# # Expert weight pieces moved to an even three-and-three schedule, with the output-projection trip reordered on ScalarE, VectorE and PE

A Trainium2 kernel in raw Bass, reviewed for correctness before it was run.

## The reference

~~~python
import numpy as np
import jax
import jax.numpy as jnp
def _softmax(x, axis=-1):
    return jax.nn.softmax(x, axis=axis)
def _gelu(x):
    return jax.nn.gelu(x, approximate=True)
def _silu(x):
    return jax.nn.silu(x)
def _sigmoid(x):
    return jax.nn.sigmoid(x)
def _layernorm(x, axis=-1, eps=1e-05):
    m = jnp.mean(x, axis=axis, keepdims=True)
    v = jnp.var(x, axis=axis, keepdims=True)
    return (x - m) / jnp.sqrt(v + eps)
def _scatter_add(tgt, idx, src, axis=0):
    return tgt.at[idx].add(src)
def _segment_sum(src, seg, n):
    return jax.ops.segment_sum(src, seg, n)
kernel_name = 'mk_prb_d1_jaxref_r2_31404b'
def setup_inputs(seed: int=0):
    np.random.seed(seed)
    _w = jnp.asarray
    def _L0_attn_setup():
        import jax, jax.numpy as jnp
        import numpy as np
        D_MODEL = 1024
        NHEAD = 16
        LN_EPS = 1e-05
        key = jax.random.key(seed)
        ks = jax.random.split(key, 6)
        scale = 1.0 / np.sqrt(D_MODEL)
        return {'x': jax.random.normal(ks[0], (4, 2048, D_MODEL), dtype=jnp.float32), 'Wq': jax.random.normal(ks[1], (D_MODEL, D_MODEL), dtype=jnp.float32) * scale, 'Wv': jax.random.normal(ks[2], (D_MODEL, D_MODEL), dtype=jnp.float32) * scale, 'Wg': jax.random.normal(ks[3], (D_MODEL, D_MODEL), dtype=jnp.float32) * scale, 'Wo': jax.random.normal(ks[4], (D_MODEL, D_MODEL), dtype=jnp.float32) * scale, 'beta': jnp.full((NHEAD,), -0.2, dtype=jnp.float32), 'ln_g': jnp.ones((D_MODEL,), dtype=jnp.float32), 'ln_b': jnp.zeros((D_MODEL,), dtype=jnp.float32)}
    _L0_attn_in = _L0_attn_setup()
    def _L0_ffn_setup():
        import jax, jax.numpy as jnp
        import numpy as np
        B, S, D = (1, 512, 1024)
        E, K, F = (64, 8, 384)
        C = 128
        def _moe(x, router_w, w1, v1, w2):
            T = x.shape[0]
            logits = x @ router_w.T
            probs = jax.nn.softmax(logits, axis=-1)
            wts, idx = jax.lax.top_k(probs, K)
            wts = wts / jnp.sum(wts, axis=-1, keepdims=True)
            R = T * K
            e_flat = idx.reshape(-1)
            tok = jnp.arange(R) // K
            order = jnp.argsort(e_flat)
            e_s, tok_s = (e_flat[order], tok[order])
            w_s = wts.reshape(-1)[order]
            counts = jnp.bincount(e_flat, length=E)
            starts = jnp.cumsum(counts) - counts
            pos = jnp.arange(R) - starts[e_s]
            valid = pos < C
            pos_c = jnp.minimum(pos, C - 1)
            xg = jnp.zeros((E, C, D), x.dtype).at[e_s, pos_c].add(jnp.where(valid[:, None], x[tok_s], 0.0))
            h = jax.nn.silu(jnp.einsum('ecd,efd->ecf', xg, w1)) * jnp.einsum('ecd,efd->ecf', xg, v1)
            y = jnp.einsum('ecf,efd->ecd', h, w2)
            yr = y[e_s, pos_c] * jnp.where(valid, w_s, 0.0)[:, None]
            return jnp.zeros((T, D), x.dtype).at[tok_s].add(yr)
        key = jax.random.key(seed)
        k0, k1, k2, k3, k4 = jax.random.split(key, 5)
        return {'hidden_states': jax.random.normal(k0, (B, S, D), jnp.float32), 'router_w': jax.random.normal(k1, (E, D), jnp.float32) * 0.02, 'w1': jax.random.normal(k2, (E, F, D), jnp.float32) * 0.02, 'v1': jax.random.normal(k3, (E, F, D), jnp.float32) * 0.02, 'w2': jax.random.normal(k4, (E, F, D), jnp.float32) * 0.02}
    _L0_ffn_in = _L0_ffn_setup()
    _d = {'L0_attn_x': _L0_attn_in['x'], 'L0_attn_Wq': _L0_attn_in['Wq'], 'L0_attn_Wv': _L0_attn_in['Wv'], 'L0_attn_Wg': _L0_attn_in['Wg'], 'L0_attn_Wo': _L0_attn_in['Wo'], 'L0_attn_beta': _L0_attn_in['beta'], 'L0_attn_ln_g': _L0_attn_in['ln_g'], 'L0_attn_ln_b': _L0_attn_in['ln_b'], 'L0_ffn_router_w': _L0_ffn_in['router_w'], 'L0_ffn_w1': _L0_ffn_in['w1'], 'L0_ffn_v1': _L0_ffn_in['v1'], 'L0_ffn_w2': _L0_ffn_in['w2']}
    _x0 = _d['L0_attn_x']
    _d['L0_attn_x'] = jax.random.normal(jax.random.fold_in(jax.random.key(seed), 1), (4, 1024, 1024), dtype=_x0.dtype)
    del _x0
    return _d
def reference(L0_attn_x, L0_attn_Wq, L0_attn_Wv, L0_attn_Wg, L0_attn_Wo, L0_attn_beta, L0_attn_ln_g, L0_attn_ln_b, L0_ffn_router_w, L0_ffn_w1, L0_ffn_v1, L0_ffn_w2):
    def _L0_attn_ref(x, Wq, Wv, Wg, Wo, beta, ln_g, ln_b):
        import jax, jax.numpy as jnp
        import numpy as np
        D_MODEL = 1024
        NHEAD = 16
        LN_EPS = 1e-05
        B, S, D = x.shape
        H = NHEAD
        Dh = D // H
        q = (x @ Wq).reshape(B, S, H, Dh)
        v = (x @ Wv).reshape(B, S, H, Dh)
        lam = jax.nn.sigmoid(beta)[None, :, None]
        v_t = jnp.moveaxis(v, 1, 0)
        def step(prev, vt):
            new = lam * prev + vt
            return (new, new)
        _, rest = jax.lax.scan(step, v_t[0], v_t[1:])
        states = jnp.concatenate([v_t[:1], rest], axis=0)
        states = jnp.moveaxis(states, 0, 1)
        y = (q * states).reshape(B, S, D)
        mu = jnp.mean(y, axis=-1, keepdims=True)
        var = jnp.var(y, axis=-1, keepdims=True)
        y = (y - mu) * jax.lax.rsqrt(var + LN_EPS) * ln_g + ln_b
        gate = jax.nn.silu(x @ Wg)
        y = y * gate
        return y @ Wo
    def _L0_ffn_ref(hidden_states, router_w, w1, v1, w2):
        import jax, jax.numpy as jnp
        import numpy as np
        B, S, D = (1, 512, 1024)
        E, K, F = (64, 8, 384)
        C = 128
        def _moe(x, router_w, w1, v1, w2):
            T = x.shape[0]
            logits = x @ router_w.T
            probs = jax.nn.softmax(logits, axis=-1)
            wts, idx = jax.lax.top_k(probs, K)
            wts = wts / jnp.sum(wts, axis=-1, keepdims=True)
            R = T * K
            e_flat = idx.reshape(-1)
            tok = jnp.arange(R) // K
            order = jnp.argsort(e_flat)
            e_s, tok_s = (e_flat[order], tok[order])
            w_s = wts.reshape(-1)[order]
            counts = jnp.bincount(e_flat, length=E)
            starts = jnp.cumsum(counts) - counts
            pos = jnp.arange(R) - starts[e_s]
            valid = pos < C
            pos_c = jnp.minimum(pos, C - 1)
            xg = jnp.zeros((E, C, D), x.dtype).at[e_s, pos_c].add(jnp.where(valid[:, None], x[tok_s], 0.0))
            h = jax.nn.silu(jnp.einsum('ecd,efd->ecf', xg, w1)) * jnp.einsum('ecd,efd->ecf', xg, v1)
            y = jnp.einsum('ecf,efd->ecd', h, w2)
            yr = y[e_s, pos_c] * jnp.where(valid, w_s, 0.0)[:, None]
            return jnp.zeros((T, D), x.dtype).at[tok_s].add(yr)
        b, s, d = hidden_states.shape
        x = hidden_states.transpose(1, 0, 2).reshape(s * b, d)
        out = _moe(x, router_w, w1, v1, w2)
        return out.reshape(s, b, d).transpose(1, 0, 2)
    x = L0_attn_x
    xn = _layernorm(x, axis=-1)
    x = x + _L0_attn_ref(xn, L0_attn_Wq, L0_attn_Wv, L0_attn_Wg, L0_attn_Wo, L0_attn_beta, L0_attn_ln_g, L0_attn_ln_b) + _L0_ffn_ref(xn, L0_ffn_router_w, L0_ffn_w1, L0_ffn_v1, L0_ffn_w2)
    return x
_drawn_inputs = setup_inputs
def setup_inputs(seed=0):
    import zlib
    import numpy as np
    out = dict(_drawn_inputs(seed))
    spreads = {'L0_attn_beta': (-0.20000000298023224, 0.6),
     'L0_attn_ln_g': (1.0, 0.2),
     'L0_attn_ln_b': (0.0, 0.1)}
    factors = {'L0_ffn_router_w': 3.898, 'L0_ffn_w1': 3.554, 'L0_ffn_v1': 3.427, 'L0_ffn_w2': 3.444}
    for name, (base, spread) in spreads.items():
        noise = np.random.default_rng([zlib.crc32(name.encode()), seed]).standard_normal(out[name].shape)
        drawn = base * np.exp(spread * noise) if base else spread * noise
        out[name] = jnp.asarray(drawn.astype(out[name].dtype))
    for name, factor in factors.items():
        out[name] = (out[name] * factor).astype(out[name].dtype)
    return out
~~~

## The kernel before

This version passed the check below.

Parts that the change does not touch are left out, as marked.

~~~python
from contextlib import ExitStack
import numpy as np
import concourse.bass as bass
from concourse import mybir
F32 = mybir.dt.float32
F32R = mybir.dt.float32r
I32 = mybir.dt.int32
ALU = mybir.AluOpType
ACT = mybir.ActivationFunctionType
AX_X = mybir.AxisListType.X
P = 128
TB = 512
NT = TB // P
SLOTS = 128
TOPK = 8
SEL = 64
EPB = 9
PIECES = 6
NEG = -3.0e38
EPS = 1e-5
def build(nc, x, proj_w, ew, router, lam_in, g_in, b_in, out, batches, seq, experts):
    D = x.shape[1]
    KC = D // P
    FF = ew.shape[3] * 4 // (KC * 2)
    FC = FF // P
    NTOK = batches * seq
    NB = NTOK // TB
    assert seq == 2 * TB and KC == 8 and experts == (NB - 1) * EPB + 1 and experts <= SEL
    PW = ew.shape[3]
    PK = KC // 4
    assert PW == PK * 2 * FF == FC * (D // 2)
    XW = D + SEL
    HT = 2 * TB * batches
    NPJ = 4 * KC
    RN = 1.0 / D
    ctx = ExitStack()
    with ctx:
        sem_of = {}
        def sem(name):
            sem_of[name] = ctx.enter_context(nc.semaphore(name))
# ... lines 41 to 43 left out
        slab = ctx.enter_context(nc.sbuf_tensor("slab", [P, slab_bytes // 4], F32))
# ... lines 45 to 71 left out
        yb = place("yb", [P, KC, TB], F32)
        z_lo = place("z_lo", [P, KC, TB], F32R, at_y)
        at_g = top[0]
        gb = place("gb", [P, KC, TB], F32)
        z_hi = place("z_hi", [P, KC, TB], F32R, at_g)
        pw_raw = place("pw_raw", [P, 2, KC, P], F32)
        pw_hi = place("pw_hi", [P, 2, KC, P], F32R)
# ... lines 79 to 134 left out
        psX = ctx.enter_context(nc.psum_tensor("psX", [P, 2, TB], F32))
        psH = ctx.enter_context(nc.psum_tensor("psH", [P, 2, TB], F32))
        psY = ctx.enter_context(nc.psum_tensor("psY", [P, 2, TB], F32))
        psA = ctx.enter_context(nc.psum_tensor("psA", [P, 2, TB], F32))
        chunks = lambda ps: ps[:, :, :].rearrange("p a (b c) -> p (a b) c", c=P)
        scratch = nc.dram_tensor("xn_scratch", (NTOK, XW), F32).ap()
# ... lines 141 to 174 left out
        s_pwhi, s_pwlo = sem("s_pwhi"), sem("s_pwlo")
        s_pj = sem("s_pj")
        s_vq = sem("s_vq")
        s_go = sem("s_go")
# ... lines 179 to 216 left out
        N_PAR = 4
        TKS = 7
        CS = 7
# ... lines 220 to 227 left out
        def phases(eng, block):
            block(0, None, False)
            with eng.Fori(1, NB - 1) as j:
                block(j, EPB * (j - 1), False)
            block(NB - 1, EPB * (NB - 2), True)
        def each_qvg(eng, body):
            with eng.Fori(0, KC // 2) as mm:
                body(mm)
        def each_out(eng, last, body):
            if last:
                with eng.Fori(0, KC // 2 - 2) as mm:
                    body(mm, True, True)
                body(KC // 2 - 2, False, True)
                body(KC // 2 - 1, False, False)
            else:
                with eng.Fori(0, KC // 2) as mm:
                    body(mm, True, True)
        def row_of(pp, h, s):
            return (NB - 1 - h) * TB + s * P - pp * (2 * TB)
# ... lines 247 to 251 left out
        def _(sp):
# ... lines 253 to 287 left out
                    reload(0)
                copy_x(2 * pp)
                store_w(0)
                if more:
                    reload(1)
                copy_x(2 * pp + 1)
                store_w(1)
            def load_proj(slot, row, n_prev=None):
                if n_prev is not None:
                    sp.wait_ge(s_pwlo, n_prev)
                sp.dma_start(pw_raw[:, slot, :, :].rearrange("p k c -> p (k c)"),
                             proj_w[row, :, :]).then_inc(s_pw[slot], 16)
            def load_piece(e, c, n_prev=None):
                if n_prev is not None:
                    sp.wait_ge(s_ewlo, n_prev)
                sp.dma_start(ew_raw[:, c % 3, :], ew[e, c, :, :]).then_inc(s_ew[c % 3], 16)
            def load_rest(e):
                load_piece(e, 4, PIECES * e + 2)
                load_piece(e, 5, PIECES * e + 3)
            def load_first(e):
                for c in range(4):
                    load_piece(e, c, PIECES * e - 2 + c)
            load_proj(0, 0)
            load_proj(1, 1)
            with sp.Fori(0, NB // 2 - 1) as pp:
                router_pair(pp, True)
            router_pair(NB // 2 - 1, False)
            load_proj(0, 2, 1)
            load_proj(1, 3, 2)
            def run(j, e0, last):
                with_e = e0 is not None
                def qvg(mm):
                    for a in range(2, 6):
                        load_proj(a % 2, 6 * mm + a + 2, n1(j, mm, a) + 1)
                    if with_e:
                        load_rest(e0 + mm + 1)
                    for a in range(6, 8):
                        load_proj(a % 2, 6 * mm + a + 2, n1(j, mm, a) + 1)
# ... lines 326 to 328 left out
                if with_e:
                    load_rest(e0 + 5)
                    load_first(e0 + 6)
                else:
                    sp.wait_ge(s_l1, SLOTS // 8)
                    sp.dma_start(l2[:, SLOTS:2 * SLOTS], l1[SEL:2 * SEL, :]).then_inc(s_l2, 16)
                def outp(mm, loads, splits):
                    if not last:
                        sp.wait_ge(s_xT, 4 * j + mm + 1)
                        sp.dma_start(xn[:, :], scratch[bass.ds((j + 1) * TB + mm * P, P), 0:D]
                                     ).then_inc(s_xnl, 16)
                    if with_e:
                        load_rest(e0 + 6 + mm)
                    for w in range(2, 4):
                        if loads:
                            load_proj(w % 2, 3 * KC + 2 * mm + w + 2, n2(j, mm, w) + 1)
                    if with_e and splits:
                        load_first(e0 + 7 + mm)
                each_out(sp, last, outp)
                if not with_e:
                    sp.wait_ge(s_ix, 5)
                    for u in range(8):
                        sp.wait_ge(s_xst[u], 16 * (NB // 2))
                    for c in range(3):
                        load_piece(0, c)
                    load_piece(0, 3, 1)
                    load_rest(0)
                    load_first(1)
            phases(sp, run)
        @block.gpsimd
        def _(pool):
            pool.sem_inc(s_sum, 1)
            pool.sem_inc(s_otf, 1)
            pool.sem_inc(s_ysf, 1)
            pool.memset(ident[:, :], 0.0).then_inc(s_const, 1)
            for h in range(2):
                pool.wait_ge(s_const, h + 1)
                pool.iota(key_iota[h * SEL:(h + 1) * SEL, :], pattern=[[-1, HT // 2]],
                          base=HT - h * (HT // 2), channel_multiplier=0).then_inc(s_const, 1)
            pool.wait_ge(s_const, 3)
            pool.affine_select(out=ident[:, :], in_=ident[:, :], compare_op=ALU.not_equal, fill=1.0, base=0,
                               pattern=[[-1, P]], channel_multiplier=1).then_inc(s_const, 1)
            pool.wait_ge(s_const, 4)
# ... lines 372 to 400 left out
            def run(j, e0, last):
                with_e = e0 is not None
                if with_e:
                    wait_alone(pool, s_smm, j)
# ... lines 405 to 419 left out
                for m in range(KC):
                    if with_e and m == KC // 2:
                        scatter(e0 + 4)
                    pool.wait_ge(s_zhi, KC * j + m + 1)
                    pool.tensor_tensor(z_lo[:, m, :], yb[:, m, :], z_hi[:, m, :].bitcast(F32),
                                       ALU.subtract).then_inc(s_zlo, 1)
                if not with_e:
                    pool.wait_ge(s_x0, 16 * NB)
                def outp(mm, loads, splits):
                    if with_e:
                        gather_next(e0 + 5 + mm)
# ... lines 431 to 437 left out
                each_out(pool, last, outp)
                if not with_e:
                    pool.wait_ge(s_ix, 5)
                    pool.wait_ge(s_wst, 16 * NB * NT)
# ... lines 442 to 447 left out
        def _(act):
# ... lines 449 to 455 left out
            def normalize(pp, h):
                act.wait_ge(s_nm, 2 * pp + h + 1)
                for s in range(NT):
                    u = NT * h + s
                    act.activation(xt[:, u, :], xt[:, u, :], ACT.Identity, bias=nmr[:, s:s + 1],
                                   scale=rs[:, s:s + 1]).then_inc(s_xn, 1)
            def router_block(pp, h, more=True):
                q = 2 * pp + h
                dst = (z_hi, xT_hi)[h]
                for s in range(NT):
                    act.wait_ge(s_pT, NT * q + s + 1)
# ... lines 467 to 470 left out
                act.wait_ge(s_rt, q + 1)
                act.activation(lgT[:, :], psA[0:SEL, 0, :], ACT.Copy).then_inc(s_lgT, 1)
                act.wait_ge(s_shf, q + 1)
                act.activation(ex[:, :, :], shf[:, :, :], ACT.Exp).then_inc(s_ex, 1)
# ... lines 475 to 480 left out
            def proj_hi(n, slot, hf, used):
                act.wait_ge(s_pw[slot], 16 * (hf + 1))
                if used is not None:
                    act.wait_ge(s_pj, used)
                act.activation(pw_hi[:, slot, :, :], pw_raw[:, slot, :, :], ACT.Copy).then_inc(s_pwhi, 1)
            def piece_hi(e, c, used=True):
                act.wait_ge(s_ew[c % 3], 16 * (2 * e + c // 3 + 1))
                if used:
                    act.wait_ge(s_ewu, PIECES * e + c - 2)
                act.activation(ew_hi[:, c % 3, :], ew_raw[:, c % 3, :], ACT.Copy).then_inc(s_ewhi, 1)
            def silu_h(e):
                act.wait_ge(s_ewu, PIECES * e + 4)
                act.activation(sh[:, :], psH[:, 0, 0:FF], ACT.Silu).then_inc(s_si, 1)
            def hT_hi_of(e):
                act.wait_ge(s_hT, e + 1)
                act.activation(hT_hi[:, :, :].rearrange("p f c -> p (f c)"), psX[:, 0, 0:FF],
                               ACT.Copy).then_inc(s_hhi, 1)
            def y_out(e, part=None):
                if part != 1:
                    act.wait_ge(s_w, e + 1)
                    act.wait_ge(s_ysf, e + 1)
                for h in range(2) if part is None else (part,):
                    wait_alone(act, s_ewu, PIECES * e + 5 + h)
                    o = act.activation(ys[:, h * TB:(h + 1) * TB], psY[:, h, :], ACT.Copy,
                                       scale=w_tab[:, bass.ds(e, 1)])
                if part != 0:
                    o.then_inc(s_ys, 1)
            def gT_hi_of(e):
                wait_alone(act, s_g, 16 * (e + 1))
                act.activation(w_tab[:, bass.ds(e, 1)], xg[:, bass.ds(e + D, 1)], ACT.Copy).then_inc(s_w, 1)
                act.wait_ge(s_gT, e + 1)
                act.activation(gT_hi[:, :, :], chunks(psX), ACT.Copy).then_inc(s_ghi, 1)
            def hidden_part(e, c0=3, nxt=True):
                for c in range(c0, PIECES):
                    piece_hi(e, c)
                silu_h(e)
                if nxt:
                    piece_hi(e + 1, 0)
            def square(j, mm, h):
                act.wait_ge(s_vq, 16 * j + 4 * mm + 2 * h + 3)
                act.wait_ge(s_sum, KC * j + 2 * mm + h + 1)
                act.activation(sq[:, :], yb[:, 2 * mm + h, :], ACT.Square).then_inc(s_sq, 1)
            def gate(j, mm, h):
                act.wait_ge(s_pj, n1(j, mm, 3 * h + 2) + 1)
                act.activation(gb[:, 2 * mm + h, :], psA[:, h, :], ACT.Silu).then_inc(s_go, 1)
            def rows6(j):
                act.wait_ge(s_tT, j + 1)
                act.activation(tok6T[:, :], psA[:, 1, :], ACT.Copy).then_inc(s_t6, 1)
            def z_his(j, i):
                for m in (2 * i, 2 * i + 1):
                    act.wait_ge(s_z, 2 * KC * j + 4 * i + 3 + m % 2)
                    act.activation(z_hi[:, m, :], yb[:, m, :], ACT.Copy).then_inc(s_zhi, 1)
            def out_copy(j, mm, w):
                act.wait_ge(s_pj, n2(j, mm, w) + 1)
                if w == 0:
                    act.wait_ge(s_otf, 4 * j + mm + 1)
                for t in (2 * w, 2 * w + 1):
                    o = act.activation(ot[:, t, :], psA[:, w, (t % 2) * 2 * P:(t % 2 + 1) * 2 * P], ACT.Copy,
                                       scale=col[:, 4, t:t + 1])
                o.then_inc(s_go, 1)
            for n in range(2):
                proj_hi(n, n, 0, None)
            def run(j, e0, last):
                with_e = e0 is not None
                def qvg(mm):
                    e = None if not with_e else e0 + mm
                    S = lambda a: proj_hi(None, a % 2, half1(j, mm, a), n1(j, mm, a) - 1)
                    S(2)
                    S(3)
                    if with_e:
                        hT_hi_of(e)
                    square(j, mm, 0)
                    gate(j, mm, 0)
                    S(4)
                    if with_e:
                        y_out(e)
                        piece_hi(e + 1, 1)
                        piece_hi(e + 1, 2)
                        gT_hi_of(e + 1)
                    S(5)
                    S(6)
                    square(j, mm, 1)
                    gate(j, mm, 1)
                    S(7)
                    if with_e:
                        hidden_part(e + 1)
                each_qvg(act, qvg)
                if with_e:
                    e = e0 + 4
                    hT_hi_of(e)
                    y_out(e, 0)
                rows6(j)
                if with_e:
                    y_out(e, 1)
                    gT_hi_of(e + 1)
                    piece_hi(e + 1, 1)
                z_his(j, 0)
                if with_e:
                    piece_hi(e + 1, 2)
                z_his(j, 1)
                if with_e:
                    piece_hi(e + 1, 3)
                z_his(j, 2)
                z_his(j, 3)
                if with_e:
                    hidden_part(e + 1, c0=4)
                def outp(mm, loads, splits):
                    e = None if not with_e else e0 + 5 + mm
                    if with_e:
                        hT_hi_of(e)
                    if not last:
                        act.wait_ge(s_xT, 4 * j + mm + 2)
                        act.activation(xT_hi[:, :, bass.ds(mm * P, P)], chunks(psH), ACT.Copy).then_inc(s_xhi, 1)
                    out_copy(j, mm, 0)
                    if with_e:
                        y_out(e)
                        piece_hi(e + 1, 1)
                        piece_hi(e + 1, 2)
                        gT_hi_of(e + 1)
                    if splits:
                        proj_hi(None, 0, half2(j, mm + 1), n2(j, mm, 1) + 1)
                        proj_hi(None, 1, half2(j, mm + 1), n2(j, mm, 1) + 1)
                    out_copy(j, mm, 1)
                    if with_e:
                        hidden_part(e + 1, nxt=splits)
                each_out(act, last, outp)
                if not with_e:
                    for c in range(3):
                        piece_hi(0, c, used=False)
                    gT_hi_of(0)
                    hidden_part(0)
            phases(act, run)
            hT_hi_of(experts - 1)
            y_out(experts - 1)
        @block.vector
        def _(dve):
            dve.sem_inc(s_vq, 1)
            dve.memset(r_hi[:, :, :].bitcast(F32), 0.0)
            dve.memset(r_lo[:, :, :].bitcast(F32), 0.0)
            dve.memset(carry[:, :], 0.0).then_inc(s_car, 1)
            dve.memset(idx[:, :], 0)
            dve.memset(ones[:, :], 1.0)
# ... lines 623 to 660 left out
            def lows(pp, h):
                dst, hi = ((z_lo, z_hi), (xT_lo, xT_hi))[h]
                for s in range(NT):
                    dve.wait_ge(s_phi, NT * (2 * pp + h) + s + 1)
                    c = slice(s * P, (s + 1) * P)
                    dve.tensor_tensor(dst[:, :, c], chunks((psX, psH)[s % 2]), hi[:, :, c].bitcast(F32),
                                      ALU.subtract).then_inc(s_plo, 1)
            def top8_of(pp, h):
                q = 2 * pp + h
                E = experts
                own = lambda i: dve.wait_ge(s_tk, TKS * q + i)
                dve.wait_ge(s_lt, q + 1)
                dve.tensor_copy(lg[:, :, :], psA[:, 1, 0:NT * SEL].rearrange("p (s e) -> p s e", e=SEL)
                                ).then_inc(s_tk, 1)
                wait_alone(dve, s_tk, TKS * q + 1)
# ... lines 676 to 716 left out
            with dve.Fori(0, NB // 2 - 1) as pp:
                pair(pp, True)
            pair(NB // 2 - 1, False)
            def extract(src, into, n, steps, copied):
                dve.max(top8[0:src.shape[0], :], src).then_inc(steps, 1)
                dve.wait_ge(steps, 2 * n + 1)
                dve.tensor_copy(into[:, bass.ds(n * 8, 8)], top8[0:src.shape[0], :]).then_inc(copied, 1)
                dve.match_replace(src, top8[0:src.shape[0], :], src, -1.0).then_inc(steps, 1)
                wait_alone(dve, steps, 2 * n + 2)
            def proj_lo(n, slot):
                dve.wait_ge(s_pwhi, n + 1)
                dve.tensor_tensor(pw_lo[:, slot, :, :], pw_raw[:, slot, :, :], pw_hi[:, slot, :, :].bitcast(F32),
                                  ALU.subtract).then_inc(s_pwlo, 1)
            def piece_lo(e, c):
                dve.wait_ge(s_ewhi, PIECES * e + c + 1)
                dve.tensor_tensor(ew_lo[:, c % 3, :], ew_raw[:, c % 3, :], ew_hi[:, c % 3, :].bitcast(F32),
                                  ALU.subtract).then_inc(s_ewlo, 1)
            def hidden(e):
                dve.wait_ge(s_si, e + 1)
                dve.tensor_tensor(hh[:, :], psH[:, 1, 0:FF], sh[:, :], ALU.mult).then_inc(s_hh, 1)
            def hidden_part(e, c0=3, nxt=True):
                for c in range(c0, PIECES):
                    piece_lo(e, c)
                hidden(e)
                if nxt:
                    piece_lo(e + 1, 0)
            def hT_lo_of(e):
                dve.wait_ge(s_hhi, e + 1)
                dve.tensor_tensor(hT_lo[:, :, :].rearrange("p f c -> p (f c)"), psX[:, 0, 0:FF],
                                  hT_hi[:, :, :].rearrange("p f c -> p (f c)").bitcast(F32),
                                  ALU.subtract).then_inc(s_hlo, 1)
            def gT_lo_of(e):
                dve.wait_ge(s_ghi, e + 1)
                dve.tensor_tensor(gT_lo[:, :, :], chunks(psX), gT_hi[:, :, :].bitcast(F32),
                                  ALU.subtract).then_inc(s_glo, 1)
            def scan(j, mm, h):
                m = 2 * mm + h
                dve.wait_ge(s_pj, n1(j, mm, 3 * h) + 1)
                dve.tensor_tensor_scan(st[:, :], lam[:, bass.ds(m, 1)].to_broadcast([P, TB]), psA[:, h, :],
                                       start[:, bass.ds(m, 1)], ALU.mult, ALU.add).then_inc(s_vq, 1)
            def times_q(j, mm, h):
                m = 2 * mm + h
                dve.wait_ge(s_pj, n1(j, mm, 3 * h + 1) + 1)
                dve.wait_ge(s_vq, 16 * j + 4 * mm + 2 * h + 2)
                dve.tensor_tensor(yb[:, m, :], psA[:, 1 - h, :], st[:, :], ALU.mult).then_inc(s_vq, 1)
                dve.tensor_copy(carry[:, bass.ds(m, 1)], st[:, TB - 1:TB]).then_inc(s_car, 1)
            def z_of(j, i):
                pair = (2 * i, 2 * i + 1)
                for m in pair:
                    dve.wait_ge(s_sh, KC * j + m + 1)
                    dve.scalar_tensor_tensor(yb[:, m, :], yb[:, m, :], ln_g[:, m:m + 1], psA[:, m % 2, :],
                                             ALU.mult, ALU.add).then_inc(s_z, 1)
                for m in pair:
                    dve.wait_ge(s_z, 2 * KC * j + 4 * i + 1 + m % 2)
                    dve.tensor_tensor(yb[:, m, :], yb[:, m, :], gb[:, m, :], ALU.mult).then_inc(s_z, 1)
            def token_var(j):
                own = lambda i: dve.wait_ge(s_col, CS * j + i)
                dve.wait_ge(s_smm, j + 1)
                dve.tensor_scalar(col[:, 0:2, :], psA[:, 0, 0:2 * NT].rearrange("p (i t) -> p i t", t=NT),
                                  RN, None, ALU.mult).then_inc(s_col, 1)
                own(1)
# ... lines 778 to 796 left out
            def run(j, e0, last):
                with_e = e0 is not None
                dve.wait_ge(s_car, KC * j + 1)
                dve.tensor_scalar(start[:, :], carry[:, :], keep[:, bass.ds(j, 1)], None,
                                  ALU.mult).then_inc(s_st0, 1)
                wait_alone(dve, s_st0, j + 1)
                if not with_e:
                    dve.wait_ge(s_key, NB // 2)
                    dve.wait_ge(s_lam, 1)
                def qvg(mm):
                    e = None if not with_e else e0 + mm
                    S = lambda a: proj_lo(n1(j, mm, a), a % 2)
                    def round_(r):
                        if not with_e:
                            extract(keys[:, :], l1, 4 * mm + r, s_ext, s_l1)
                    round_(0)
                    scan(j, mm, 0)
                    S(2)
                    round_(1)
                    times_q(j, mm, 0)
                    S(3)
                    if with_e:
                        hT_lo_of(e)
                    round_(2)
                    S(4)
                    if with_e:
                        piece_lo(e + 1, 1)
                        piece_lo(e + 1, 2)
                        gT_lo_of(e + 1)
                    round_(3)
                    scan(j, mm, 1)
                    S(5)
                    times_q(j, mm, 1)
                    S(6)
                    S(7)
                    if with_e:
                        hidden_part(e + 1)
                each_qvg(dve, qvg)
                token_var(j)
                if with_e:
                    e = e0 + 4
                    hT_lo_of(e)
                else:
                    dve.wait_ge(s_l1, SLOTS // 8)
                    dve.tensor_copy(l2[:, 0:SLOTS], l1[0:SEL, :]).then_inc(s_lf, 1)
                token_six(j)
                z_of(j, 0)
                if with_e:
                    gT_lo_of(e + 1)
                    piece_lo(e + 1, 1)
                z_of(j, 1)
                if with_e:
                    piece_lo(e + 1, 2)
                z_of(j, 2)
                if with_e:
                    piece_lo(e + 1, 3)
                z_of(j, 3)
                if with_e:
                    hidden_part(e + 1, c0=4)
                if not with_e:
                    dve.wait_ge(s_l2, 16)
                    dve.wait_ge(s_lf, 1)
                def outp(mm, loads, splits):
                    if with_e:
                        e = e0 + 5 + mm
                        hT_lo_of(e)
                    else:
                        for r in range(4):
                            extract(l2[:, :], lf, 4 * mm + r, s_mrg, s_lf)
                    if not last:
                        dve.wait_ge(s_xhi, 4 * j + mm + 1)
                        c = bass.ds(mm * P, P)
                        dve.tensor_tensor(xT_lo[:, :, c], chunks(psH), xT_hi[:, :, c].bitcast(F32),
                                          ALU.subtract).then_inc(s_xlo, 1)
                    if with_e:
                        piece_lo(e + 1, 1)
                        piece_lo(e + 1, 2)
                        gT_lo_of(e + 1)
                    if splits:
                        proj_lo(n2(j, mm, 2), 0)
                        proj_lo(n2(j, mm, 3), 1)
                    if with_e:
                        hidden_part(e + 1, nxt=splits)
                each_out(dve, last, outp)
                if not with_e:
                    own = lambda i: dve.wait_ge(s_ix, i)
                    dve.wait_ge(s_lfT, 1)
                    dve.tensor_scalar(ka[:, :], psX[:, 0, 0:SEL], -1.0, float(2 * HT), ALU.mult,
                                      ALU.add).then_inc(s_ix, 1)
                    own(1)
                    dve.tensor_scalar(kb[:, :], ka[:, :], batches - 1, seq.bit_length() - 1, ALU.bitwise_and,
                                      ALU.logical_shift_left).then_inc(s_ix, 1)
                    own(2)
                    dve.tensor_scalar(kc[:, :], ka[:, :], HT - 1, batches.bit_length() - 1, ALU.bitwise_and,
                                      ALU.logical_shift_right).then_inc(s_ix, 1)
                    own(3)
                    dve.tensor_tensor(idx[:, 0:experts], kb[:, 0:experts], kc[:, 0:experts],
                                      ALU.add).then_inc(s_ix, 2)
                    for c in range(3):
                        piece_lo(0, c)
                    gT_lo_of(0)
                    hidden_part(0)
            phases(dve, run)
            hT_lo_of(experts - 1)
        @block.tensor
        def _(pe):
            def three(dst, l_hi, l_lo, r_hi_, r_lo_, first, last):
                pe.matmul(dst, l_hi, r_hi_, start=first, stop=False)
                pe.matmul(dst, l_hi, r_lo_, start=False, stop=False)
# ... lines 906 to 914 left out
            def router_block(pp, h):
                q = 2 * pp + h
                hi, lo = ((z_hi, z_lo), (xT_hi, xT_lo))[h]
                for s in range(NT):
                    pe.wait_ge(s_xn, NT * q + s + 1)
# ... lines 920 to 927 left out
                for k in range(KC):
                    three(psA[:, 0, :], r_hi[:, k, :], r_lo[:, k, :], hi[:, k, :], lo[:, k, :], k == 0, False)
                    o = pe.matmul(psA[:, 0, :], r_lo[:, k, :], lo[:, k, :], start=False, stop=k == KC - 1)
                o.then_inc(s_rt, 1)
                wait_alone(pe, s_lgT, q + 1)
                for s in range(NT):
                    o = pe.transpose(psA[:, 1, s * SEL:(s + 1) * SEL], lgT[:, s * P:(s + 1) * P],
                                     ident[0:SEL, 0:SEL])
                o.then_inc(s_lt, 1)
# ... lines 937 to 940 left out
                for s in range(NT):
                    o = pe.transpose(psY[:, 0, s * P:(s + 1) * P], mk[:, s, :], ident[:, :])
                o.then_inc(s_mT, 1)
            def proj(n, bank, slot, hi, lo):
                pe.wait_ge(s_pwlo, n + 1)
                for k in range(KC):
                    o = three(psA[:, bank, :], pw_hi[:, slot, k, :], pw_lo[:, slot, k, :], hi[:, k, :],
                              lo[:, k, :], k == 0, k == KC - 1)
                o.then_inc(s_pj, 1)
            def qvg_proj(j, mm, a):
                vq = {0: 0, 2: 1, 3: 2, 5: 3}
                go = {0: -1, 1: 0, 4: 1}
                if a in vq:
                    pe.wait_ge(s_vq, 16 * j + 4 * mm + vq[a] + 1)
                if a in go:
                    pe.wait_ge(s_go, 16 * j + 2 * mm + go[a] + 2)
                proj(n1(j, mm, a), a % 2, a % 2, xT_hi, xT_lo)
            def out_proj(j, mm, w):
                if w == 0:
                    pe.wait_ge(s_go, 16 * j + 7 + 2 * mm + 2)
                    pe.wait_ge(s_zlo, KC * (j + 1))
                    pe.wait_ge(s_pwlo, n2(j, mm, 1) + 1)
                else:
                    pe.wait_ge(s_go, 16 * j + 8 + 2 * mm + 2)
                for t in (2 * w, 2 * w + 1):
                    c = slice(t * P, (t + 1) * P)
                    for k in range(KC):
                        o = three(psA[:, w, (t % 2) * 2 * P:(t % 2 + 1) * 2 * P], z_hi[:, k, c], z_lo[:, k, c],
                                  pw_hi[:, :, k, :], pw_lo[:, :, k, :], k == 0, k == KC - 1)
                o.then_inc(s_pj, 1)
            def gather_turn(e):
                pe.wait_ge(s_g, 16 * (e + 1))
                for k in range(KC):
                    o = pe.transpose(psX[:, k // 4, (k % 4) * P:(k % 4 + 1) * P], xg[:, k * P:(k + 1) * P],
                                     ident[:, :])
                o.then_inc(s_gT, 1)
            def hidden_mm(e, parts=range(4)):
                for c in parts:
                    if c == 0:
                        pe.wait_ge(s_glo, e + 1)
                    pe.wait_ge(s_ewlo, PIECES * e + c + 1)
                    for kk in range(PK):
                        k = PK * c + kk
                        for w in range(2):
                            cols = slice((2 * kk + w) * FF, (2 * kk + w + 1) * FF)
                            o = three(psH[:, w, 0:FF], gT_hi[:, k, :], gT_lo[:, k, :], ew_hi[:, c % 3, cols],
                                      ew_lo[:, c % 3, cols], k == 0, k == KC - 1)
                    o.then_inc(s_ewu, 1)
            def hidden_turn(e):
# ... lines 990 to 992 left out
                o.then_inc(s_hT, 1)
            def output_mm(e, halves=range(2)):
                for h in halves:
                    if h == 0:
                        pe.wait_ge(s_hlo, e + 1)
                    c = 4 + h
                    pe.wait_ge(s_ewlo, PIECES * e + c + 1)
                    for f in range(FC):
                        cols = slice(f * TB, (f + 1) * TB)
                        o = three(psY[:, h, :], hT_hi[:, f, :], hT_lo[:, f, :], ew_hi[:, c % 3, cols],
                                  ew_lo[:, c % 3, cols], f == 0, f == FC - 1)
                    o.then_inc(s_ewu, 1)
            def token_sums(j):
# ... lines 1006 to 1008 left out
                for i, t in enumerate((y_sum, q_sum)):
                    for s in range(NT):
                        o = pe.matmul(psA[:, 0, i * NT + s:i * NT + s + 1], t[:, s * P:(s + 1) * P],
                                      ones[:, 0:1], start=True, stop=True)
                o.then_inc(s_smm, 1)
            def token_turn(j):
                pe.wait_ge(s_col, CS * j + 7)
                for t in range(NT):
                    o = pe.transpose(psA[:, 1, t * P:(t + 1) * P], tok6[:, t, :], ident[:, :])
                o.then_inc(s_tT, 1)
            def shifts(j, i):
                if i == 0:
                    pe.wait_ge(s_t6, j + 1)
                for m in (2 * i, 2 * i + 1):
                    if i > 0:
                        pe.wait_ge(s_z, 2 * KC * j + 4 * i - 3 + m % 2)
                    pe.matmul(psA[:, m % 2, :], ln6T[:, m, :], tok6T[:, :], start=True, stop=True
                              ).then_inc(s_sh, 1)
            def run(j, e0, last):
                with_e = e0 is not None
                if with_e:
                    wait_alone(pe, s_xlo, 4 * j)
                def qvg(mm):
                    e = None if not with_e else e0 + mm
                    qvg_proj(j, mm, 0)
                    qvg_proj(j, mm, 1)
# ... lines 1035 to 1037 left out
                    if with_e:
                        output_mm(e)
                        gather_turn(e + 1)
                    qvg_proj(j, mm, 3)
                    qvg_proj(j, mm, 4)
# ... lines 1043 to 1045 left out
                each_qvg(pe, qvg)
                e = None if not with_e else e0 + 4
                token_sums(j)
                if with_e:
                    hidden_turn(e)
                    output_mm(e, (0,))
                token_turn(j)
                if with_e:
                    output_mm(e, (1,))
                shifts(j, 0)
                if with_e:
                    gather_turn(e + 1)
                    hidden_mm(e + 1, (0,))
                for i in range(1, 4):
                    shifts(j, i)
                    if with_e:
                        hidden_mm(e + 1, (i,))
                def outp(mm, loads, splits):
                    out_proj(j, mm, 0)
                    if with_e:
                        e = e0 + 5 + mm
                        hidden_turn(e)
                    if not last:
                        pe.wait_ge(s_xnl, 16 * (4 * j + mm + 1))
                        for k in range(KC):
                            o = pe.transpose(psH[:, k // 4, (k % 4) * P:(k % 4 + 1) * P],
                                             xn[:, k * P:(k + 1) * P], ident[:, :])
                        o.then_inc(s_xT, 1)
                    if with_e:
                        output_mm(e)
                        gather_turn(e + 1)
                    out_proj(j, mm, 1)
                    if with_e:
                        hidden_mm(e + 1)
                each_out(pe, last, outp)
                if not with_e:
                    pe.wait_ge(s_lf, 1 + SLOTS // 8)
                    pe.transpose(psX[:, 0, 0:SEL], lf[:, :], ident[0:SEL, 0:SEL]).then_inc(s_lfT, 1)
                    pe.wait_ge(s_ix, 5)
                    gather_turn(0)
                    hidden_mm(0)
            phases(pe, run)
            hidden_turn(experts - 1)
            output_mm(experts - 1)
def kernel(L0_attn_x, L0_attn_Wq, L0_attn_Wv, L0_attn_Wg, L0_attn_Wo, L0_attn_beta, L0_attn_ln_g,
           L0_attn_ln_b, L0_ffn_router_w, L0_ffn_w1, L0_ffn_v1, L0_ffn_w2):
    import concourse.bacc as bacc
    from concourse.bass_utils import run_bass_kernel_spmd
    B, S, D = L0_attn_x.shape
    E, F, _ = L0_ffn_w1.shape
    K, H = D // P, L0_attn_beta.shape[0]
    NB = B * S // TB
# ... lines 1098 to 1114 left out
    aps = {n: nc.dram_tensor(n + "_dram", a.shape, F32, kind="ExternalInput").ap() for n, a in arrays.items()}
    out = nc.dram_tensor("out_dram", (B * S, D), F32, kind="ExternalOutput").ap()
# ... lines 1117 to 1121 left out
~~~

## The change

The change splits each expert's six weight pieces into two loads of three. It moves the split of piece 0 from the end of the previous expert's hidden part to just after the hidden activations are turned. In the output-projection trip, the second half of `out_proj` is cut into two tiles that cover waits on PE. The expert's output product and the next gather turn now come before the transposes of the next block's activations, so ScalarE and VectorE split the gathered tokens earlier and PE has less idle time.

~~~diff
--- before.py
+++ after.py
@@ -301,12 +301,12 @@
                 if n_prev is not None:
                     sp.wait_ge(s_ewlo, n_prev)
                 sp.dma_start(ew_raw[:, c % 3, :], ew[e, c, :, :]).then_inc(s_ew[c % 3], 16)
             def load_rest(e):
-                load_piece(e, 4, PIECES * e + 2)
-                load_piece(e, 5, PIECES * e + 3)
+                for c in range(3):
+                    load_piece(e, 3 + c, PIECES * e + 1 + c)
             def load_first(e):
-                for c in range(4):
+                for c in range(3):
                     load_piece(e, c, PIECES * e - 2 + c)
             load_proj(0, 0)
             load_proj(1, 1)
             with sp.Fori(0, NB // 2 - 1) as pp:
@@ -350,9 +350,8 @@
                     for u in range(8):
                         sp.wait_ge(s_xst[u], 16 * (NB // 2))
                     for c in range(3):
                         load_piece(0, c)
-                    load_piece(0, 3, 1)
                     load_rest(0)
                     load_first(1)
             phases(sp, run)
         @block.gpsimd
@@ -509,14 +508,12 @@
                 wait_alone(act, s_g, 16 * (e + 1))
                 act.activation(w_tab[:, bass.ds(e, 1)], xg[:, bass.ds(e + D, 1)], ACT.Copy).then_inc(s_w, 1)
                 act.wait_ge(s_gT, e + 1)
                 act.activation(gT_hi[:, :, :], chunks(psX), ACT.Copy).then_inc(s_ghi, 1)
-            def hidden_part(e, c0=3, nxt=True):
+            def hidden_part(e, c0=3):
                 for c in range(c0, PIECES):
                     piece_hi(e, c)
                 silu_h(e)
-                if nxt:
-                    piece_hi(e + 1, 0)
             def square(j, mm, h):
                 act.wait_ge(s_vq, 16 * j + 4 * mm + 2 * h + 3)
                 act.wait_ge(s_sum, KC * j + 2 * mm + h + 1)
                 act.activation(sq[:, :], yb[:, 2 * mm + h, :], ACT.Square).then_inc(s_sq, 1)
@@ -548,8 +545,9 @@
                     S(2)
                     S(3)
                     if with_e:
                         hT_hi_of(e)
+                        piece_hi(e + 1, 0)
                     square(j, mm, 0)
                     gate(j, mm, 0)
                     S(4)
                     if with_e:
@@ -567,8 +565,9 @@
                 each_qvg(act, qvg)
                 if with_e:
                     e = e0 + 4
                     hT_hi_of(e)
+                    piece_hi(e + 1, 0)
                     y_out(e, 0)
                 rows6(j)
                 if with_e:
                     y_out(e, 1)
@@ -587,23 +586,25 @@
                 def outp(mm, loads, splits):
                     e = None if not with_e else e0 + 5 + mm
                     if with_e:
                         hT_hi_of(e)
+                        piece_hi(e + 1, 0)
+                    out_copy(j, mm, 0)
+                    if with_e:
+                        y_out(e)
+                        gT_hi_of(e + 1)
                     if not last:
                         act.wait_ge(s_xT, 4 * j + mm + 2)
                         act.activation(xT_hi[:, :, bass.ds(mm * P, P)], chunks(psH), ACT.Copy).then_inc(s_xhi, 1)
-                    out_copy(j, mm, 0)
-                    if with_e:
-                        y_out(e)
+                    if with_e:
                         piece_hi(e + 1, 1)
                         piece_hi(e + 1, 2)
-                        gT_hi_of(e + 1)
                     if splits:
                         proj_hi(None, 0, half2(j, mm + 1), n2(j, mm, 1) + 1)
                         proj_hi(None, 1, half2(j, mm + 1), n2(j, mm, 1) + 1)
                     out_copy(j, mm, 1)
                     if with_e:
-                        hidden_part(e + 1, nxt=splits)
+                        hidden_part(e + 1)
                 each_out(act, last, outp)
                 if not with_e:
                     for c in range(3):
                         piece_hi(0, c, used=False)
@@ -733,14 +734,12 @@
                                   ALU.subtract).then_inc(s_ewlo, 1)
             def hidden(e):
                 dve.wait_ge(s_si, e + 1)
                 dve.tensor_tensor(hh[:, :], psH[:, 1, 0:FF], sh[:, :], ALU.mult).then_inc(s_hh, 1)
-            def hidden_part(e, c0=3, nxt=True):
+            def hidden_part(e, c0=3):
                 for c in range(c0, PIECES):
                     piece_lo(e, c)
                 hidden(e)
-                if nxt:
-                    piece_lo(e + 1, 0)
             def hT_lo_of(e):
                 dve.wait_ge(s_hhi, e + 1)
                 dve.tensor_tensor(hT_lo[:, :, :].rearrange("p f c -> p (f c)"), psX[:, 0, 0:FF],
                                   hT_hi[:, :, :].rearrange("p f c -> p (f c)").bitcast(F32),
@@ -816,8 +815,9 @@
                     times_q(j, mm, 0)
                     S(3)
                     if with_e:
                         hT_lo_of(e)
+                        piece_lo(e + 1, 0)
                     round_(2)
                     S(4)
                     if with_e:
                         piece_lo(e + 1, 1)
@@ -835,8 +835,9 @@
                 token_var(j)
                 if with_e:
                     e = e0 + 4
                     hT_lo_of(e)
+                    piece_lo(e + 1, 0)
                 else:
                     dve.wait_ge(s_l1, SLOTS // 8)
                     dve.tensor_copy(l2[:, 0:SLOTS], l1[0:SEL, :]).then_inc(s_lf, 1)
                 token_six(j)
@@ -859,8 +860,10 @@
                 def outp(mm, loads, splits):
                     if with_e:
                         e = e0 + 5 + mm
                         hT_lo_of(e)
+                        piece_lo(e + 1, 0)
+                        gT_lo_of(e + 1)
                     else:
                         for r in range(4):
                             extract(l2[:, :], lf, 4 * mm + r, s_mrg, s_lf)
                     if not last:
@@ -870,14 +873,13 @@
                                           ALU.subtract).then_inc(s_xlo, 1)
                     if with_e:
                         piece_lo(e + 1, 1)
                         piece_lo(e + 1, 2)
-                        gT_lo_of(e + 1)
                     if splits:
                         proj_lo(n2(j, mm, 2), 0)
                         proj_lo(n2(j, mm, 3), 1)
                     if with_e:
-                        hidden_part(e + 1, nxt=splits)
+                        hidden_part(e + 1)
                 each_out(dve, last, outp)
                 if not with_e:
                     own = lambda i: dve.wait_ge(s_ix, i)
                     dve.wait_ge(s_lfT, 1)
@@ -954,21 +956,24 @@
                     pe.wait_ge(s_vq, 16 * j + 4 * mm + vq[a] + 1)
                 if a in go:
                     pe.wait_ge(s_go, 16 * j + 2 * mm + go[a] + 2)
                 proj(n1(j, mm, a), a % 2, a % 2, xT_hi, xT_lo)
-            def out_proj(j, mm, w):
-                if w == 0:
+            def out_proj(j, mm, w, tiles=(0, 1)):
+                if 0 not in tiles:
+                    pass
+                elif w == 0:
                     pe.wait_ge(s_go, 16 * j + 7 + 2 * mm + 2)
                     pe.wait_ge(s_zlo, KC * (j + 1))
                     pe.wait_ge(s_pwlo, n2(j, mm, 1) + 1)
                 else:
                     pe.wait_ge(s_go, 16 * j + 8 + 2 * mm + 2)
-                for t in (2 * w, 2 * w + 1):
-                    c = slice(t * P, (t + 1) * P)
+                for t in tiles:
+                    c = slice((2 * w + t) * P, (2 * w + t + 1) * P)
                     for k in range(KC):
-                        o = three(psA[:, w, (t % 2) * 2 * P:(t % 2 + 1) * 2 * P], z_hi[:, k, c], z_lo[:, k, c],
+                        o = three(psA[:, w, t * 2 * P:(t + 1) * 2 * P], z_hi[:, k, c], z_lo[:, k, c],
                                   pw_hi[:, :, k, :], pw_lo[:, :, k, :], k == 0, k == KC - 1)
-                o.then_inc(s_pj, 1)
+                if 1 in tiles:
+                    o.then_inc(s_pj, 1)
             def gather_turn(e):
                 pe.wait_ge(s_g, 16 * (e + 1))
                 for k in range(KC):
                     o = pe.transpose(psX[:, k // 4, (k % 4) * P:(k % 4 + 1) * P], xg[:, k * P:(k + 1) * P],
@@ -1064,18 +1069,18 @@
                     out_proj(j, mm, 0)
                     if with_e:
                         e = e0 + 5 + mm
                         hidden_turn(e)
+                        out_proj(j, mm, 1, (0,))
+                        output_mm(e)
+                        gather_turn(e + 1)
                     if not last:
                         pe.wait_ge(s_xnl, 16 * (4 * j + mm + 1))
                         for k in range(KC):
                             o = pe.transpose(psH[:, k // 4, (k % 4) * P:(k % 4 + 1) * P],
                                              xn[:, k * P:(k + 1) * P], ident[:, :])
                         o.then_inc(s_xT, 1)
-                    if with_e:
-                        output_mm(e)
-                        gather_turn(e + 1)
-                    out_proj(j, mm, 1)
+                    out_proj(j, mm, 1, (1,) if with_e else (0, 1))
                     if with_e:
                         hidden_mm(e + 1)
                 each_out(pe, last, outp)
                 if not with_e:
~~~

## The check

The check is the build for the chip, then a run in the instruction-level simulator with its race detector on. The run must end, and the outputs must be finite and agree with the reference within bounds. The ways it can end:

A. it passes
B. a data race: two accesses to the same memory (SBUF, PSUM or DRAM) that nothing orders, a PSUM bank conflict among them
C. a semaphore race: a wait that different increments can meet, or an increment or clear that is not ordered with a wait and can change what the wait sees
D. deadlock or hang: instructions wait on each other for ever, whether the build finds the cycle, the simulator stops, or the run times out
E. NaN or inf turns up in an output or on the way
F. wrong values: finite, but they differ from the reference by more than the check allows
G. a read of memory that was never written or still holds another tile's data, or an access out of bounds
H. the build refuses the kernel: no space, an operand or instruction that the hardware rules do not allow, or a check of the builder such as low-precision accumulation
I. the chip stops the program with an error

## The review, before the run

**Weight pieces, raw slots.** Piece N = 6e+c reuses the slot of N-3, so its load must wait for `s_ewlo >= N-2`.
- `load_rest` uses `PIECES * e + 1 + c` for piece 3+c, and `load_first` uses `PIECES * e - 2 + c`. Both equal N-2.
- Block 0 loads pieces 0 to 2 of expert 0, then `load_rest(0)` and `load_first(1)`. Block 1 goes on with `load_rest(1)`.
- In the last block `load_first(e0 + 7 + mm)` stops at mm=2 with e0+9 = experts-1, and `load_rest` reaches the same expert at mm=3. Nothing loads expert 64.

**Weight pieces, split slots.** `piece_hi` still waits for `s_ewu >= 6e+c-2`. The orders on ACT and DVE agree in qvg, the middle part and outp: piece 0 after the hT split, then 1, 2, then 3 to 5. Dropping `nxt` is safe because piece 0 is now always of expert e+1, which is at most experts-1.

**Deadlock.**
- In qvg, SP reaches `load_rest(e+1)` after the lows of a=5, and DVE has done pieces 0 to 2 of e+1 by then.
- In outp, PE's first tile of w=1 waits for `out_copy(j, mm - 1, 1)`, or at mm=0 for the block's gates, not for `out_copy(j, mm, 0)`. For `out_copy(j, mm, 0)` ACT needs `hidden_turn(e)` and `out_proj` w=0, both earlier on PE, besides an already requested piece 0 and `s_otf`.
- `load_rest` in outp needs pieces 0 to 2, which DVE does before `proj_lo`. No cycle found.

**psA and pw.** Tile 0 of w=1 gives no increment and tile 1 gives the single `s_pj`. So `out_copy(j, mm, 1)` and both `proj_hi` calls still wait for both tiles. Tile 0 has stopped before tile 1 starts its own group in that bank.

**psX and psY.** `gather_turn(e+1)` follows `output_mm(e)`, whose `s_hlo` wait covers both hT reads of psX. `output_mm(e+1)` waits for an hT split that ACT issues after `y_out(e)`.

**xn.** The refill waits for `s_xT`, which still follows the transposes.

**psH, the place that deserves the least trust.** In outp of a block with experts that is not last, psH is used this way:
1. PE transposes xn into `psH[:, k // 4, ...]`, both banks, and raises `s_xT`.
2. ACT reads `chunks(psH)` into `xT_hi`, then DVE reads `chunks(psH)` into `xT_lo` and raises `s_xlo`.
3. PE runs `hidden_mm(e + 1)`, which writes `psH[:, w, 0:FF]`, FF = 384, in both banks.

Step 3 must wait for step 2. No line waits for `s_xlo` or `s_xhi` there; the only `s_xlo` wait shown on PE is at the start of `run`. Part 0 of `hidden_mm` waits for `s_glo >= e+2` and `s_ewlo >= 6(e+1)+1`.

Before the change, DVE did the `xT_lo` subtraction first and `gT_lo_of(e + 1)` later, so the `s_glo` wait implied that psH had been read. Now DVE runs `hT_lo_of(e)`, `piece_lo(e + 1, 0)`, `gT_lo_of(e + 1)`, and only then `dve.wait_ge(s_xhi, ...)` and the subtraction. ACT likewise does `gT_hi_of(e + 1)` before the xT copy. Both values that part 0 waits for can be reached before either psH read.

Between the transposes and part 0, PE has only `out_proj(j, mm, 1, (1,))`, where `if 0 not in tiles: pass` removes the wait. Its 24 matmuls of 256 columns give time but no order. By the Trainium skill's "VectorE: DVE Perf Modes" cycle table, the two PSUM reads of 1024 elements take about 1.0 and 1.2 µs plus semaphore delays. The matmuls take about 2.6 µs at one pass and 2.4 GHz, so the margin is thin.

Part 1 waits for piece 1, which follows the subtraction on DVE, but part 0 has already written both banks. The first case is j=1, mm=0, and it recurs in blocks 1 to 6. Block 0 is safe, because its `gT_lo_of(0)` comes after every xT subtraction. Block 7 does no xT work.

The Trainium skill's "PSUM — Partial Sum Buffer" also makes a PE write beside an ACT or DVE read of one bank and quadrant a collision.

**Numerics and shapes.** Operands and sums are unchanged; only a lost psH value could alter them.

A 0.04, B 0.88, C 0.01, D 0.02, E 0.01, F 0.02, G 0.01, H 0.01, I 0.00
Forecast: B

## The result

The version failed with a data race.

~~~text
PsumBankConflict: PSUM bank conflict (core 0): PE WRITE(psH) and the earlier Activation READ(psH) both use PSUM bank 2, partitions 0-31, and nothing orders them: the earlier instruction is Activation instruction #289 and engine PE is only synchronized with Activation instructions through #288. Two engines may not access one 2048-byte PSUM bank within the same 32-partition quadrant at the same time, reads included and whether or not their bytes overlap (here partitions 0-127 on Activation and 0-127 on PE): the bank is one single-ported RAM per partition and the hardware does not arbitrate. On trn2 the NEFF runs to completion and NRT reports TRAINIUM_NC_ERROR_TYPE_PSUM_COLLISION (NRT_EXEC_COMPLETED_WITH_ERR, code 1004), a colliding read can return corrupted data and a colliding Activation or DVE write is mostly dropped; measured for every pairing of a PE write, an Activation read or write and a DVE read or write in one block, clean across quadrants and across banks. Order the two with a semaphore wait, or put them on different banks. (neuron-cc's scheduler fences such pairs, in a pass concourse does not run; Tile serializes the accesses to each PSUM bank.)
Prior Instruction I-2455 : ACT Activation out=[dt.float32r@xT_hi_64_set:R[Activation_tmp_2453][[4096, 128], [512, 8], [1, 128]]] in=[dt.float32@psH_set:[[1024, 128], [1, 1024]], 0, 1, 0] func=ActivationFunctionType.Copy  update:S[s_xhi]++1
Current Instruction I-5665 :  PE Matmult wait:S[s_ewlo]>=R[PE_tmp_5662] out=[dt.float32@psH_set:[[1024, 128], [1, 384]]] in=[dt.float32r@ew_hi_83_set:[[4608, 128], [1, 384]], dt.float32r@gT_hi_86_set:[[1024, 128], [1, 128]]] start_tensor_calc=True stop_tensor_calc=False tile_size=(128, 128) tile_position=(0, 0) 
~~~

## The repair

A later version passed the same check. Against the failing version:

~~~diff
--- before.py
+++ after.py
@@ -1075,18 +1075,20 @@
                         gather_turn(e + 1)
                     if not last:
                         pe.wait_ge(s_xnl, 16 * (4 * j + mm + 1))
                         for k in range(KC):
                             o = pe.transpose(psH[:, k // 4, (k % 4) * P:(k % 4 + 1) * P],
                                              xn[:, k * P:(k + 1) * P], ident[:, :])
                         o.then_inc(s_xT, 1)
                     out_proj(j, mm, 1, (1,) if with_e else (0, 1))
                     if with_e:
+                        if not last:
+                            pe.wait_ge(s_xlo, 4 * j + mm + 1)
                         hidden_mm(e + 1)
                 each_out(pe, last, outp)
                 if not with_e:
                     pe.wait_ge(s_lf, 1 + SLOTS // 8)
                     pe.transpose(psX[:, 0, 0:SEL], lf[:, :], ident[0:SEL, 0:SEL]).then_inc(s_lfT, 1)
                     pe.wait_ge(s_ix, 5)
                     gather_turn(0)
                     hidden_mm(0)
             phases(pe, run)
~~~

## Why

**The lines at fault.** In `outp`, `psH` serves two jobs within one trip. PE transposes `xn` into it. ACT (`chunks(psH)` into `xT_hi`) and then DVE (`xT_lo`) read it back. After that, `hidden_mm(e + 1)` on PE overwrites `psH[:, w, 0:FF]`. Between those reads and that write PE had no direct wait for them: its only printed `s_xlo` wait is `wait_alone(pe, s_xlo, 4 * j)` at the head of `run`.

**What ordered them before.** In the passing version DVE ran `dve.wait_ge(s_xhi, 4 * j + mm + 1)`, then the `xT_lo` subtraction, and only later `gT_lo_of(e + 1)`, which raises `s_glo`. Part 0 of `hidden_mm(e + 1)` waits with `pe.wait_ge(s_glo, e + 1)`, its own `e` being the next expert. That wait therefore implied that the ACT read, which raises `s_xhi`, and the DVE read were both done. It was written for the gT data and guarded `psH` through the program order of the reading engines.

**What the change did.** DVE now runs `hT_lo_of(e)`, `piece_lo(e + 1, 0)`, `gT_lo_of(e + 1)`, and only then the `s_xhi` wait and the subtraction. ACT runs `out_copy(j, mm, 0)` and `gT_hi_of(e + 1)` before the xT copy. Both semaphores that part 0 waits on, `s_glo` and `s_ewlo`, can now reach their values while `psH` is still unread. The remaining PE work in between, `out_proj(j, mm, 1, (1,) ...)`, takes the `pass` branch and waits for nothing.

**The message.**
- `psX` and `psH` are each two banks and are the first two of four PSUM tensors that fill all eight, so bank 2 is `psH[:, 0, :]`.
- The prior instruction is the ACT copy from `psH` to `xT_hi` that updates `s_xhi`.
- The current one is a matmul waiting on `s_ewlo`, 384 columns wide, with `start_tensor_calc=True`. `start` is `k == 0`, so it belongs to part 0 with w = 0.
- "Only synchronized with Activation instructions through #288" fits an order that reaches ACT through `s_glo` and `s_ghi`, since the activation just before the xT copy is now the `gT_hi` copy.

**The repair.** It adds `pe.wait_ge(s_xlo, 4 * j + mm + 1)` under `if not last:` before `hidden_mm(e + 1)`. In the printed code `s_xlo` rises once per `outp` trip of every block but the last, block 0 included. The total after trip (j, mm) is therefore 4j + mm + 1, which agrees with the existing wait for `4 * j`. DVE raises it after the subtraction, which itself follows the `s_xhi` wait, so one wait covers both reads.

This is a cure. PE really holds until the banks have been read, and the last block, which does no xT work, skips the wait. It adds no cycle: DVE needs `gather_turn(e + 1)` and the xn transposes, both earlier on PE, and the repaired version passed the check.

**Not involved.** The three-and-three piece loads, the dropped `nxt`, the moved piece 0 and the split of `out_proj` into tiles all stay in the repaired version unchanged.

**Not settled.** The message names no trip. By the code the first exposed trip is j = 1, mm = 0. The tool stopped at the ACT read. The DVE read was unordered by the same argument, but no run shows it reported. Putting `gT_lo_of(e + 1)` back behind the subtraction on DVE should also restore the order, at the cost of the earlier gT split (not run).

## On a chip

It could do harm: the Trainium skill's "PSUM — Partial Sum Buffer" records that a TensorE write beside a ScalarE or VectorE read of one bank and quadrant ends with status 1004 and mostly wrong data in the read. By the code the bytes also overlap (384 of the 512 columns of each bank), so a late read would put hidden-layer values into the next block's `xT_hi` or `xT_lo`. Whether the accesses really meet depends on timing that nothing shown measures.

## The review in hindsight

The review was right in letter and cause. The deciding step was to ask of `psH` which line makes its next writer wait, and to find that none did directly: "No line waits for `s_xlo` or `s_xhi` there". It then compared DVE's order before and after, and saw that the old `s_glo` wait had "implied that psH had been read". The tool named the same pair, an ACT read for `xT_hi` and the first matmul of part 0. The review also saw that the matmuls of the second tile give "time but no order".

One real flaw is in the timing aside. It set about 1.0 and 1.2 µs of reads against 2.6 µs of matmuls, as if the xT reads started as soon as the transposes ended. In the new order ACT first does the `gT_hi` copy and DVE first does the `gT_lo` subtraction, each over the same 1024 elements.

Counted from `s_gT` with the same formulas, the DVE read ends after about 1.0 + 1.2 + 1.2 = 3.4 µs. PE would arrive after about 0.4 µs of transposes plus 2.6 µs, at one pass and 2.4 GHz. On that estimate (not run) PE arrives before the DVE read of the two banks ends, though it starts on the bank that DVE reads first, so the margin is smaller than the review made it. The forecast did not depend on it.

## What to carry to other kernels

When a change reorders work on a reading engine, list every buffer whose release was implied by a semaphore raised later in that engine's program order. A wait named for one tensor (`s_glo` for gT) may be the only thing that protects another (`psH`). Before moving the increment earlier, check what else stood before it, and give the next writer a wait on the semaphore of every reader, or of one whose own wait already covers the others, with its count worked out per trip. Matmuls placed in between give time, not order.
